# A change to a kernel

A Trainium2 kernel in raw Bass for eight cores. Each change is traced through the code before it is run; then its result is given, and at the end why.

## The inputs

The reference program's inputs, by name, type and shape, before any split over the cores:

~~~text
L0_attn_x: float32 [8, 512, 128]
L0_attn_w_qkv: float32 [384, 128]
L0_attn_w_proj: float32 [128, 128]
L0_attn_b_proj: float32 [128]
L0_ffn_Wr: float32 [128, 8]
L0_ffn_br: float32 [8]
L0_ffn_W1: float32 [8, 128, 128]
L0_ffn_b1: float32 [8, 128]
L0_ffn_W2: float32 [8, 128, 128]
L0_ffn_b2: float32 [8, 128]
L1_attn_Wq: float32 [128, 128]
L1_attn_bq: float32 [128]
L1_attn_Wk: float32 [128, 128]
L1_attn_bk: float32 [128]
L1_attn_Wv: float32 [128, 128]
L1_attn_bv: float32 [128]
L1_attn_Wo: float32 [128, 128]
L1_attn_bo: float32 [128]
L1_ffn_w_gate: float32 [352, 128]
L1_ffn_w_up: float32 [352, 128]
L1_ffn_w_down: float32 [128, 352]
~~~

## The kernel

This version passes the check below. Parts that the changes do not touch are left out, as marked.

~~~python
from contextlib import ExitStack
import concourse.bass as bass
from concourse import mybir
CORES = 8
P = 128
T, D = 512, 128
NT = T // P
H, DH = 16, 8
HG = 4
G = H // HG
E = 8
CAP = CORES * T // E
I = 352
IP = 384
IC = IP // P
BLOCK = 16
U = H * NT
LAG = 26
PVLAG = 2
LAST_LAG, LAST_PVLAG = 16, 8
HALF = T // 2
PAIR = 2
S_RING, RING = 2, 3
P_RING = 4
ROWS = 64
# ... lines 26 to 35 left out
EPS = 1e-5
# ... lines 37 to 42 left out
OWN, LAST = 0, CORES
UNITS = range(CORES + 1)
START = [n * U for n in range(CORES)] + [(CORES + 3) * U]
ATTENTION = [(at + 16 * g, (kind, g)) for g in range(G) for at, kind in ((15, "negsplit"), (19, "neg"))]
# ... lines 47 to 52 stand in the diff
    (56, "o"), (58, "osum"), (60, "oscale"))] + [(84, ("open",)), (88, ("oback",)), (90, ("proj",)), (90, ("again",)), (91, ("rest",))]
# ... lines 54 to 57 left out
PREPARE_BESIDE = [
    (-74, ("load",)), (-60, ("stats", 0)), (-58, ("ln", 0)), (-44, ("xT", 0)), (-40, ("q", 0)), (-36, ("q", 1)),
# ... lines 60 to 67 stand in the diff
                (144, ("equal",)), (146, ("rank",)), (148, ("argmax",)), (150, ("tally",))]
EXPERTS = [(138, ("gate",)), (140, ("xg",)), (144, ("maskT",)), (144, ("xgT",))]
# ... lines 70 to 82 stand in the diff
    (92, ("xmax", 0)), (93, ("fqx", 0)), (94, ("fmx", 0)), (95, ("xmax", 1)), (96, ("fqx", 1)), (97, ("fmx", 1)),
    (110, ("xqT", 0)), (111, ("silu", 0)), (111, ("up", 0)), (112, ("silu", 1)), (112, ("up", 1)), (113, ("xqT", 1)),
    (114, ("hid", 0)), (115, ("hid", 1)),
    (116, ("hmax", 0)), (117, ("silu", 2)), (117, ("up", 2)), (118, ("hscale", 0)), (119, ("silu", 3)),
    (119, ("up", 3)), (120, ("hrec", 0)), (121, ("hid", 2)), (122, ("hlow", 0)), (123, ("fqh", 0)), (124, ("hid", 3)),
    (125, ("hmax", 1)), (126, ("hmagic", 0)), (127, ("fmh", 0)), (128, ("hscale", 1)), (129, ("hrec", 1)),
# ... lines 89 to 103 stand in the diff
           (130, ("warm", 5, "hrec1")), (131, ("warm", 5, "hv1")), (133, ("warm", 5, "hm1"))],
}
def halved(kind, unit):
    return OWN < unit < LAST if kind in ("q", "k", "v") else kind == "proj" and unit < LAST - 1
# ... lines 108 to 113 left out
def pieces_of(unit):
    if unit == OWN + 1:
        return sorted([(-START[unit] - 32, ("load",))] + ATTENTION + PROJECT_BESIDE + PREPARE_BESIDE[1:]
                      + ROUTE_BESIDE, key=lambda s: s[0])
# ... lines 118 to 124 stand in the diff
SCHEDULE = sorted(((START[unit] + at, piece, unit) for unit in UNITS for at, piece in pieces_of(unit)),
                  key=lambda s: s[0])
STEPS = range(SCHEDULE[0][0], SCHEDULE[-1][0] + 1)
# ... lines 128 to 134 stand in the diff
    for unit in UNITS:
# ... lines 136 to 139 left out
    for unit in UNITS:
# ... lines 141 to 150 left out
    for unit in UNITS:
# ... lines 152 to 162 left out
    of, turn, wide = {}, 0, 0
    for step in STEPS:
        at = turned_at(step)
# ... lines 166 to 169 left out
        for piece, unit in AT_STEP[step]:
# ... lines 171 to 181 left out
BANK = banks()
SOURCE = {("h", 0, 0): ("xgT",), ("y", 0, 0): ("h", E - 1, 1), ("silu", 0): ("xqT", 0), ("silu", 2): ("xqT", 1), ("down", 0): ("hqT", 1),
          ("down", 1): ("hqT", NT - 1), ("logits",): ("xT", 2)}
# ... lines 185 to 190 left out
def layer_of(unit):
    return int(unit == LAST)
# ... lines 193 to 195 left out
        at = summed_at(step - 2 * half)
# ... lines 197 to 203 left out
def vector_reads_at(step):
    def late(at, piece, unit):
        if piece[0] not in ("proj", "logits") or tile_at(at, 0) is None:
            return 0
        return 4 if piece[0] == "logits" and logits_turned(unit) else 2
    return [(step - n, piece, unit) for n in (4, 2, 0) for piece, unit in AT_STEP.get(step - n, [])
# ... lines 210 to 216 stand in the diff
    return OWN < unit < LAST - 1
def ordinals():
    n, of = {}, {}
# ... lines 220 to 222 left out
    for step in STEPS:
# ... lines 224 to 229 left out
        for unit, block, cols in columns_at(step):
            if cols.stop == T:
                event("block", unit, block)
        for piece, unit in AT_STEP[step]:
# ... lines 234 to 242 left out
def upto(kind, *at):
    return ORDINAL[(kind,) + at] + 1
def times(piece, unit):
    return ORDINAL[("piece", piece), unit] + 1
def fills(piece, unit):
    return ORDINAL[("fill", BANK[piece, unit]), piece, unit] + 1
def two_layers(nc, x, wq0, wk0, wv0, wp0, bp0, wr, br, w1, b1, w2, b2,
               wq1, bq1, wk1, bk1, wv1, bv1, wo1, bo1, wg, wu, wd, earlier, out):
    with ExitStack() as ctx:
        def sb(name, shape, dt=F32):
            return ctx.enter_context(nc.sbuf_tensor(name, shape, dt))
        def sem(name):
            return ctx.enter_context(nc.semaphore(name))
        ident = sb("ident", [P, P])
        identb = sb("identb", [P, P], BF16)
        upto_here = sb("upto_here", [P, P], BF16)
        before = sb("before", [P, P], BF16)
        onesb = sb("onesb", [P, P], BF16)
        iota8 = sb("iota8", [P, NT, E], I32)
        power = sb("power", [P, NT])
# ... lines 263 to 265 left out
        wqk_in = [[sb(f"w{n}{l}_in", [P, P]) for n in "qk"] for l in range(2)]
        wqk = [[sb(f"w{n}{l}", [P, P]) for n in "qk"] for l in range(2)]
        wv = [sb(f"wv{l}", [P, P]) for l in range(2)]
        wo = [sb(f"wo{l}", [P, P]) for l in range(2)]
        bo = [sb(f"bo{l}", [P, P]) for l in range(2)]
        bqk1 = sb("bqk1", [P, 2])
        bq1s = sb("bq1s", [P, 1])
# ... lines 273 to 276 left out
        br_sb = sb("br_sb", [P, E])
        earlier_sb = sb("earlier_sb", [P, CORES])
# ... lines 279 to 284 left out
        wamax, wscale, wrec = (sb(f"w{n}", [P, 3, IP // BLOCK]) for n in ("amax", "scale", "rec"))
# ... lines 286 to 298 left out
        oT = sb("oT", [P, T])
        qk_f = sb("qk_f", [P, 2, T])
        qk_rest = sb("qk_rest", [P, 2, T])
        parts = sb("parts", [P, 2 * 3, T], BF16)
        x0 = x2 = sb("x_before", [P, NT, D])
        x1 = x3 = sb("x_after", [P, NT, D])
# ... lines 305 to 310 stand in the diff
        rstd = sb("rstd", [P, 4, NT])
        xc = xq = sb("xc", [P, NT, D])
        xg = sb("xg", [P, NT, D])
        xgT = sb("xgT", [P, T])
        xn = sb("xn", [P, NT, D])
        xT = sb("xT", [P, T])
        xT_routed = sb("xT_routed", [P, T])
        logitT = sb("logitT", [P, P])
        logit_wide = sb("logit_wide", [P, NT, SQUARE])
        logit = logit_wide[:, :, 0:E]
        behind = sb("behind", [P, NT, E])
        top = sb("top", [P, NT])
        equal = sb("equal", [P, NT, E])
        rank = sb("rank", [P, NT, E])
        first = sb("first", [P, NT])
        mask = sb("mask", [P, NT, E])
        own_mask = sb("own_mask", [P, NT, E])
        own_maskb = sb("own_maskb", [P, NT, E], BF16)
        tally = sb("tally", [P, NT, E])
        tallyb = sb("tallyb", [P, NT, E], BF16)
# ... lines 331 to 335 left out
        taken = sb("taken", [P, NT])
# ... lines 337 to 342 left out
        silu2, hm, y_out, hq = (free[:, at:at + n * w].rearrange("p (n w) -> p n w", n=n)
                                for at, n, w in ((0, NT, I), (NT * I, NT, I), (2 * NT * I, NT, D),
# ... lines 345 to 354 stand in the diff
        half_square = sb("half_square", [P, NT])
# ... lines 356 to 358 left out
        raw, wval, wmagic = (sb(name, [P, 3, IP])[:] for name in ("raw", "wval", "wmagic"))
        wgrid = wval
# ... lines 361 to 364 left out
        ps_side = [bank(f"ps_ring{n}")[:] for n in range(RING)]
# ... lines 366 to 371 left out
        qkv_weights_in = sem("qkv_weights_in")
        raw_in = sem("raw_in")
        bo_in = sem("bo_in")
        weights_in = [sem(f"weights_in{n}") for n in range(2)]
# ... lines 376 to 379 left out
        w_ready = sem("w_ready")
# ... lines 381 to 389 left out
        stats_ready = sem("stats_ready")
# ... lines 391 to 398 left out
        copied = [sem(f"copied{n}") for n in range(BANKS)]
        var_ready = sem("var_ready")
        rstd_ready = [sem(f"rstd_ready{n}") for n in range(4)]
        xn_ready = [sem(f"xn_ready{n}") for n in range(4)]
        parts_ready = [sem(f"parts_ready_{n}") for n in "qk"]
        qk_rows = [[sem(f"qk_rows{s}{g}") for g in range(G)] for s in range(2)]
        placed = [sem(f"placed{l}") for l in range(2)]
        xb_ready = sem("xb_ready")
        shifted_ready = sem("shifted_ready")
        expl_ready = sem("expl_ready")
        mask_ready = sem("mask_ready")
# ... lines 410 to 416 stand in the diff
        xrec_ready = sem("xrec_ready")
# ... lines 418 to 430 left out
        SCALE = (float(DH) ** -0.5, float(D) ** -0.5)
        N_FIRST, N_CONSTS = 3, 6
        raw_loads = [(n, c, w[P * c:min(P * (c + 1), I), :]) for n, w in ((0, wg), (1, wu)) for c in range(IC)]
        qkv_loads = [(wqk_in[0][0], wq0), (wqk_in[0][1], wk0), (wv[0], wv0)]
        loads = [[(dst[:], src) for dst, src in of] for of in (
            ((wo[0], wp0), (wr_sb, wr), (br_sb, br.partition_broadcast(P)), (earlier_sb, earlier.partition_broadcast(P)),
             (w1_sb, w1), (w2_sb, w2), (b1_sb, b1)),
            ((wqk_in[1][0], wk1), (wqk_in[1][1], wq1), (wv[1], wv1), (wo[1], wo1),
             (bo[1], bo1.partition_broadcast(P)), (bv1_sb, bv1.partition_broadcast(P))))]
# ... lines 440 to 446 left out
        def by_group(w, g):
            return w.rearrange("k (d g b a) -> k g a d b", g=G, b=2, a=2)[:, g]
# ... lines 449 to 456 left out
        def bcast(m, n):
            return m.unsqueeze(len(m.shape)).to_broadcast(list(m.shape) + [n])
        def blocks(m, d):
            return m.rearrange("p t (b k) -> p t b k", k=BLOCK)
        def wait_copied(engine, piece, unit):
            engine.wait_ge(copied[BANK[piece, unit]], fills(piece, unit))
# ... lines 463 to 465 left out
        def wait_filled(engine, piece, unit):
            engine.wait_ge(filled[BANK[piece, unit]], fills(piece, unit))
# ... lines 468 to 487 left out
        def split_in_three(engine, op, part, src, rest, done, first=True):
# ... lines 489 to 503 left out
        def elementwise(engine, op, step, piece, unit):
# ... lines 505 to 508 left out
            if kind == "ln":
                n = piece[1]
                if op is nc.vector:
                    engine.wait_ge(rstd_ready[n], times(piece, unit))
                    for t in range(NT):
                        last = op.tensor_scalar(xn[:, t, :], norm_of(n, unit)[:, t, :], moments[:, n, t, 0:1],
# ... lines 515 to 520 stand in the diff
                last.then_inc(xn_ready[n], 1)
            if kind in ("qsplit", "ksplit"):
# ... lines 523 to 536 left out
            if kind == "xb":
                if unit == 0:
                    engine.wait_ge(bo_in, 16)
                if unit == LAST:
                    engine.wait_ge(weights_in[1], 16 * len(loads[1]))
# ... lines 542 to 547 stand in the diff
            if kind == "xg":
                engine.wait_ge(gate_ready, 1)
                op.tensor_tensor(xg[:], xn[:], bcast(gate[:], D), ALU.mult).then_inc(xg_ready, 1)
# ... lines 551 to 644 left out
        def _(pool):
# ... lines 646 to 682 left out
            for step in STEPS:
                for piece, unit in AT_STEP[step]:
# ... lines 685 to 694 left out
                    if kind == "negsplit":
# ... lines 696 to 701 left out
                        neg = negmax[:, unit % 2, first:last].rearrange("p (h t a) -> p a h t", a=2, t=NT)
                        split_in_three(pool, gp, lambda n: negparts_by_part[:, n, :, hs], neg, negrest[:, :, hs],
                                       negparts_ready)
                    if kind == "place":
# ... lines 706 to 719 stand in the diff
                        gp.tensor_scalar(var_eps[:, 3, :], sumsq[:], 1.0 / D, EPS, ALU.mult, ALU.add)
                        pool.drain()
                        gp.tensor_tensor(rstd[:, 3, :], var_eps[:, 3, :], power[:], ALU.pow)
                        pool.drain()
# ... lines 724 to 728 left out
                        gp.memset(hq[:, :, I:IP], 0.0).then_inc(hq_padded, 1)
                    if kind == "wval":
                        pool.wait_ge(w_scaled, 1)
# ... lines 732 to 744 stand in the diff
                        elementwise(pool, gp, step, piece, unit)
# ... lines 746 to 748 left out
        def _(act):
# ... lines 750 to 755 left out
            for step in STEPS:
# ... lines 757 to 765 left out
                for piece, unit in AT_STEP[step]:
# ... lines 767 to 770 left out
                    if kind == "neg":
# ... lines 772 to 774 left out
                        sc.activation(negT[sent, :], ps[sent, 0:P // 2].bitcast(BF16), ACT.Copy)\
                          .then_inc(ps_copied, 1)
                    if kind == "xqT":
                        tokens = slice(HALF * piece[1], HALF * (piece[1] + 1))
# ... lines 779 to 790 stand in the diff
                          .then_inc(copied[bank], 1)
                    if kind in ("xT", "xgT"):
                        dst = xgT if kind == "xgT" else xT_routed if piece == ("xT", 2) else xT
                        wait_filled(act, piece, unit)
                        sc.activation(dst[:], ps[:], ACT.Copy).then_inc(ps_copied, 1)
# ... lines 796 to 802 stand in the diff
                        if scalar_rounds(step, unit):
                            sc.activation(parts[:, 3 * j, :], ps[:], ACT.Identity, bias=bias, scale=scale)\
                              .then_inc(parts_ready[j], 1)
                        if unit != OWN:
# ... lines 807 to 812 stand in the diff
                        wait_filled(act, piece, unit)
                        sc.activation(vx[unit % 2][:, tiles_of(piece), :, 0:DH],
                                      ps[:].rearrange("p (t h j) -> p t h j", t=NT, j=DH)[:, tiles_of(piece)],
                                      ACT.Copy).then_inc(ps_copied, 1)
# ... lines 817 to 851 left out
        def _(pe):
            te = nc.tensor
            pe.wait_ge(consts_ready, N_FIRST)
            def wait_side_free(step, piece, unit):
                wait_bank_free(pe, piece, unit)
# ... lines 857 to 863 stand in the diff
                for t in tiles:
                    last = te.transpose(ps[:, P * t:P * (t + 1)], src(t), ident[:])
                last.then_inc(ps_filled, 1)
# ... lines 867 to 869 left out
            def event(name, unit):
# ... lines 871 to 881 stand in the diff
                    "hamax0": (hamax_ready, 1), "hamax1": (hamax_ready, 2),
                    "hrec0": (hrec_ready, 1), "hrec1": (hrec_ready, 2), "hv1": (hv_ready, 2), "hm1": (hm_ready, 2),
                }[name]
            for step in STEPS:
# ... lines 886 to 941 left out
                        last.then_inc(block_done, 1)
# ... lines 943 to 949 stand in the diff
                            wait_copied(pe, ("turned", U - 1), unit if step > START[unit] else unit - 1)
                        pe.wait_ge(*event(piece[2], unit))
                        keep_warm(piece[1])
                    if kind == "neg":
                        pe.wait_ge(negparts_ready, 3 * upto("neg", unit, piece[1]))
# ... lines 955 to 971 stand in the diff
                        for t in range(NT):
                            last = te.matmul(ps[:, P * t:P * (t + 1)], oT[:, P * t:P * (t + 1)], wo[1][:],
                                             start=False, stop=(t == NT - 1))
                        last.then_inc(ps_filled, 1)
                    elif kind == "proj":
                        if unit == 0:
                            pe.wait_ge(weights_in[0], 16 * len(loads[0]))
                        pe.wait_ge(oT_ready, unit + 1)
                        for t in range(NT)[tiles_of(piece)]:
                            last = te.matmul(ps[:, P * t:P * (t + 1)], oT[:, P * t:P * (t + 1)], wo[layer][:],
# ... lines 982 to 988 stand in the diff
                            pe.wait_ge(placed[layer], 1)
                        te.matmul(ps[:, tokens_of(piece)], wqk[layer]["qk".index(kind)][:], xT[:, tokens_of(piece)],
                                  start=True, stop=True)\
                          .then_inc(ps_filled, 1)
# ... lines 993 to 1000 left out
                    if kind == "logits" and logits_turned(unit):
# ... lines 1002 to 1004 left out
                        last.then_inc(ps_filled, 1)
                    elif kind == "logits":
                        for t in range(NT):
                            last = te.matmul(ps[:, E * t:E * (t + 1)], xT_routed[:, P * t:P * (t + 1)], wr_sb[:],
# ... lines 1009 to 1022 stand in the diff
                        pe.wait_ge(consts_ready, N_CONSTS)
                        for t in range(NT):
                            last = te.transpose(ps[0:E, P * t:P * (t + 1)], own_mask[:, t, :], ident[:])
                        last.then_inc(ps_filled, 1)
# ... lines 1027 to 1057 left out
                    if kind == "down":
# ... lines 1059 to 1062 left out
                                                 start=(c == 0), stop=(c == IC - 1))
# ... lines 1064 to 1070 stand in the diff
                                                ident[0:rows, 0:rows])
                        last.then_inc(ps_filled, 1)
        @block.vector
        def _(dve):
# ... lines 1075 to 1096 left out
            for step in STEPS:
# ... lines 1098 to 1103 left out
                for at, piece, unit in vector_reads_at(step):
# ... lines 1105 to 1136 left out
                    if kind == "oscale":
# ... lines 1138 to 1140 left out
                        ve.tensor_tensor(o_sb[:, :, values].rearrange("p b (n d) -> p b n d", n=WITH),
                                         pv_turned[:, :, 0:WITH * DH].rearrange("p b (n d) -> p b n d", n=WITH),
                                         bcast(rsum[:], DH), ALU.mult).then_inc(o_scaled, 1)
# ... lines 1144 to 1150 stand in the diff
                        ts = tiles_of(piece)
                        ve.tensor_tensor(after[:, ts, :], ps[:].rearrange("p (t d) -> p t d", t=NT)[:, ts, :],
                                         xb[slot][:, ts, :], ALU.add)\
                          .then_inc(ps_copied, 1)
# ... lines 1155 to 1159 left out
                    if kind == "logits":
                        if unit == OWN:
                            dve.wait_ge(weights_in[0], 16 * len(loads[0]))
                        if logits_turned(unit):
# ... lines 1164 to 1169 stand in the diff
                                             br_sb[:].unsqueeze(1).to_broadcast([P, NT, E]), ALU.add)\
                              .then_inc(ps_copied, 1)
# ... lines 1172 to 1192 left out
                    if kind == "tally":
                        dve.wait_ge(where_ready, unit + 1)
                        chosen = bcast(first[:], E)
                        if unit == OWN:
                            ve.tensor_tensor(own_mask[:], behind[:], chosen, ALU.is_equal)
                            ve.tensor_tensor(own_maskb[:], behind[:], chosen, ALU.is_equal).then_inc(mask_ready, 1)
# ... lines 1199 to 1209 stand in the diff
                        dve.drain()
                        ve.reciprocal(gate[:], esum[:]).then_inc(gate_ready, 1)
                    if kind == "count":
                        wait_filled(dve, piece, unit)
                        ve.scalar_tensor_tensor(out=keep[:], in0=ps[:, 0:NT * E].rearrange("p (t e) -> p t e", t=NT),
                                                scalar=float(CAP), in1=own_mask[:], op0=ALU.is_lt, op1=ALU.mult)\
# ... lines 1216 to 1226 stand in the diff
                        ps, ps_copied = ps_side[BANK[("y", t, a), unit]], copied[BANK[("y", t, a), unit]]
                        if a == 0:
                            ve.tensor_scalar(routed[:, t, :], ps[:, 0:D], gate[:, t:t + 1], None, ALU.mult)\
                              .then_inc(ps_copied, 1)
                        else:
                            dve.drain()
                            ve.scalar_tensor_tensor(out=routed[:, t, :], in0=ps[:, 0:D], scalar=gate[:, t:t + 1],
# ... lines 1234 to 1251 stand in the diff
                        wait_filled(dve, ("proj",), unit)
# ... lines 1253 to 1342 left out
    for core in range(CORES):
# ... lines 1344 to 1353 left out
~~~

## The check

Each version is built for the chip and then run in the instruction-level simulator with its race detector on. The run must end, and the outputs must be finite and agree with the reference within bounds. A version can fail by a data race, a semaphore race, a deadlock, NaN or inf, wrong values, a read of memory that it has not written, or a refusal by the build. The simulator fills memory that was never written with NaN and refuses most reads of bytes that still belong to an earlier tile. The race detector takes semaphore waits and drains, with what follows from them, as order. Queue order serves between TensorE's matmuls and transposes, except in the row-tile case below; on another engine it does not order a compute instruction's write after an earlier compute instruction's read, whatever the distance. It also counts as data races, when nothing orders them, two engines on one PSUM bank and 32-partition quadrant, reads included; two matmuls from different row tiles of one tiling mode into one bank and quadrant; and two Pool instructions in which different Q7 cores both read or both write the same 16 partitions, the cores being counted from each operand's start partition. A wait on an engine's compute instruction covers its earlier compute instructions. Most reads of SBUF or PSUM bytes last written under another tensor's name are refused, padding included.

## Change 1, to the kernel above

~~~diff
--- before.py
+++ after.py
@@ -47,6 +47,8 @@
 ATTENTION += [(at + 16 * (WITH * f + WITH - 1), (kind, f)) for f in range(G // WITH) for at, kind in (
     (44, "o"), (46, "osum"), (48, "oscale"))] + [(98, ("oback",))]
 PROJECT = [(100, ("proj",))]
+PROJECT_LAST = [(94, ("open",)), (100, ("proj",)), (101, ("projT",)), (101, ("square",)), (102, ("deviation",)),
+                (103, ("copyT",))]
 PROJECT_BESIDE = [(104, ("proj", 0)), (108, ("proj", 1))]
 ATTENTION_LAST = [(at + 8 * q, (kind, q)) for q in range(H // PAIR) for at, kind in ((7, "negsplit"), (11, "neg"))]
 ATTENTION_LAST += [(at + 26 * f, (kind, f)) for f in range(G // WITH) for at, kind in (
@@ -60,8 +62,7 @@
     (-32, ("qsplit",)), (-32, ("k", 0)), (-28, ("k", 1)), (-24, ("ksplit",)), (-14, ("xb",)), (-8, ("v", 0)),
     (-4, ("v", 1)), (-11, ("rows", 0)), (-5, ("rows", 1)), (7, ("rows", 2)), (21, ("rows", 3)),
 ]
-ROUTE = [(102, ("stats", 2)), (104, ("ln", 2)), (113, ("xT", 2)), (117, ("logits",)), (119, ("top",)),
-         (121, ("equal",)), (123, ("rank",)), (125, ("argmax",)), (127, ("tally",))]
+ROUTE = [(117, ("logits",)), (119, ("top",)), (121, ("equal",)), (123, ("rank",)), (125, ("argmax",)), (127, ("tally",))]
 ROUTE_OWN = [(112, ("stats", 2)), (114, ("ln", 2)), (128, ("xT", 2)), (132, ("logits",)), (135, ("top",)),
              (137, ("equal",)), (139, ("rank",)), (141, ("argmax",)), (143, ("tally",))]
 ROUTE_BESIDE = [(112, ("stats", 2)), (114, ("ln", 2)), (128, ("xT", 2)), (136, ("logits",)), (141, ("top",)),
@@ -70,13 +71,16 @@
 HSTEP = ([2 * U + at for at in (48, 52)] + [n * U + at for n in (3, 4) for at in (4, 12, 16, 48, 52)]
          + [5 * U + at for at in (4, 12, 16, 48)])
 EXPERTS += [(at, ("h", n // 2, n % 2)) for n, at in enumerate(HSTEP)]
-YSTEP = {(t, a): (5 * U + 52, 6 * U + 12, 6 * U + 48, 6 * U + 52)[2 * t + a] if t < 2 else (LAST - 1) * U + 101
+YSTEP = {(t, a): (5 * U + 52, 6 * U + 12, 6 * U + 48, 6 * U + 52)[2 * t + a] if t < 2 else (LAST - 1) * U + (69, 75, 80, 85)[2 * t + a - 4]
          for t in range(NT) for a in range(2)}
 EXPERTS += [(at, ("y", *n)) for n, at in YSTEP.items()]
-EXPERTS += [(at + (13 if n[0] > 1 else 3), ("gated", *n)) for n, at in YSTEP.items()]
+EXPERTS += [(at + 3, ("gated", *n)) for n, at in YSTEP.items()] + [(60, ("centre", 0))]
+BOTH = START[LAST - 1] - START[LAST]
 PREPARE_LAST = [
-    (-60, ("count",)), (-59, ("x2",)), (-43, ("stats", 1)), (-42, ("ln", 1)), (-38, ("xT", 1)), (-36, ("k",)),
-    (-35, ("q",)), (-34, ("qsplit",)), (-34, ("ksplit",)), (-31, ("v",)), (-30, ("xb",)), (-32, ("xbc",)),
+    (BOTH + 88, ("full",)), (BOTH + 88, ("stats", 1)), (BOTH + 89, ("ln", 1)), (BOTH + 90, ("forms",)),
+    (-60, ("count",)), (-59, ("choose",)), (-38, ("xT", 1)), (-36, ("k",)), (-35, ("q",)),
+    (-34, ("remain", 1)), (-34, ("remain", 0)), (-34, ("middle", 1)), (-34, ("low", 1)), (-34, ("middle", 0)),
+    (-34, ("low", 0)), (-31, ("v",)), (-30, ("x2",)), (-30, ("xb",)), (-29, ("xbc",)),
 ] + [(-33, ("rows", g)) for g in range(G)] + [(-46, ("zeros",))]
 GATED = [
     (92, ("square",)), (93, ("factors",)),
@@ -89,15 +93,15 @@
     (130, ("hlow", 1)), (131, ("fqh", 1)), (132, ("hmagic", 1)), (133, ("fmh", 1)), (134, ("hqT", 0)),
     (135, ("hqT", 1)), (137, ("hqT", 2)), (138, ("hqT", 3)), (139, ("down", 0)), (140, ("down", 1)),
 ]
-WEIGHTS = [(82, ("centre",)), (65, ("wscale",)), (67, ("wval",)), (78, ("wmagic",)), (80, ("wround",)), (103, ("wT", 0)), (118, ("wT", 1)),
-           (122, ("wT", 2))]
+WEIGHTS = [(82, ("centre", 1)), (65, ("wscale",)), (67, ("wval",)), (78, ("wmagic",))]
+WEIGHTS += [(START[LAST] - START[LAST - 1] + at + 8 * n, (kind, n)) for kind, at in (("wround", 8), ("wT", 17))
+            for n in range(3)]
 LATER = [(22, ("loads", 0)), (38, ("loads", 1)), (U + 6, ("biases", 0)), (2 * U + 6, ("biases", 1)),
          (3 * U + 6, ("biases", 2)), (4 * U + 6, ("biases", 3)), (5 * U + 6, ("raw",)), (5 * U + 40, ("place",))]
 WARM = {
     OWN: [(-57, ("warm", 12, "consts")), (-23, ("warm", 16, "v"))],
-    LAST - 1: [(99, ("warm", 5, "turned")), (112, ("warm", 4, "rstd2")), (114, ("warm", 3, "xn2")),
-               (118, ("warm", 5, "logits"))],
-    LAST: [(-59, ("warm", 7, "count")), (-43, ("warm", 5, "stats1")), (-39, ("warm", 4, "rstd1")),
+    LAST - 1: [(118, ("warm", 5, "logits"))],
+    LAST: [(-59, ("warm", 4, "count")),
            (-32, ("warm", 8, "first_q")), (-29, ("warm", 6, "first_v")),
            (94, ("warm", 5, "xrec0")), (95, ("warm", 7, "xm0")),
            (120, ("warm", 5, "hamax0")), (123, ("warm", 5, "hrec0")), (125, ("warm", 5, "hamax1")),
@@ -118,7 +122,7 @@
     beside = [(-50 - 2 * int(s[1][0] == "stats"), s[1]) if unit == OWN + 3 and s[1] in (("stats", 0), ("ln", 0)) else s
               for s in PREPARE_BESIDE]
     return ((ATTENTION_LAST if unit == LAST else ATTENTION)
-            + ([] if unit == LAST else PROJECT_BESIDE if halved("proj", unit) else PROJECT)
+            + ([] if unit == LAST else PROJECT_BESIDE if halved("proj", unit) else PROJECT_LAST if unit == LAST - 1 else PROJECT)
             + (PREPARE_LAST + GATED if unit == LAST else PREPARE if unit == OWN else beside)
             + ([] if unit == LAST else ROUTE_OWN if unit == OWN else ROUTE if unit == LAST - 1 else ROUTE_BESIDE)
             + (EXPERTS + LATER if unit == OWN else []) + (WEIGHTS if unit == LAST - 1 else []) + WARM.get(unit, []))
@@ -128,7 +132,7 @@
 AT_STEP = {step: [] for step in STEPS}
 for _at, _piece, _unit in SCHEDULE:
     AT_STEP[_at].append((_piece, _unit))
-FILLING = ("neg", "proj", "again", "rest", "xT", "q", "k", "v", "logits", "count", "maskT", "xgT", "h", "y", "xqT",
+FILLING = ("neg", "proj", "projT", "again", "rest", "xT", "q", "k", "v", "logits", "count", "maskT", "xgT", "h", "y", "xqT",
            "silu", "up", "hqT", "down", "wT")
 BANKS = RING + S_RING * PAIR
 def tile_at(step, lag):
@@ -210,7 +214,7 @@
             if late(step - n, piece, unit) == n]
 def vector_does(step, piece, unit):
     return (tile_at(step, 0) is None and (step > 0 or unit == OWN)
-            and (piece, unit) not in ((("xb",), OWN), (("ksplit",), LAST), (("fqh", 0), LAST), (("fmh", 0), LAST)))
+            and (piece, unit) not in ((("xb",), OWN), (("fqh", 0), LAST), (("fmh", 0), LAST)))
 def scalar_rounds(step, unit):
     return tile_at(step, 0) is None and (step > 0 or unit == OWN)
 def logits_turned(unit):
@@ -305,6 +309,7 @@
         x1_own = sb("x_after_own", [P, NT, D])
         routed = sb("routed", [P, NT, D])
         xb = [sb(f"xb{s}", [P, NT, D]) for s in range(2)]
+        squares = sb("squares", [P, T])
         stats = sb("stats", [P, NT, 6])
         moments = sb("moments", [P, 4, NT, 2])
         var_eps = sb("var_eps", [P, 4, NT])
@@ -345,10 +350,12 @@
                                                  (2 * NT * I + T, NT, IP)))
         hid, hqT = (hidden[:, at:at + n * w].rearrange("p (n w) -> p n w", n=n)
                     for at, n, w in ((0, NT, I), (NT * I, NT, IP)))
-        wo_c = sb("wo_c", [P, P])
-        bo_c = sb("bo_c", [P, P])
+        wo_c = [sb(f"wo_c{l}", [P, P]) for l in range(2)]
+        bo_c = [sb(f"bo_c{l}", [P, P]) for l in range(2)]
         means_in = sb("means_in", [P, 2, 6])
         means = sb("means", [P, 2, 2])
+        own_norm = sb("own_norm", [P, 2, NT])
+        mean_of = sb("mean_of", [P, 2, NT])
         xbc = sb("xbc", [P, NT, D])
         sumsq = sb("sumsq", [P, NT])
         half_rstd = sb("half_rstd", [P, NT])
@@ -410,7 +417,9 @@
         tally_ready = sem("tally_ready")
         gate_ready = sem("gate_ready")
         xg_ready = sem("xg_ready")
-        centred = sem("centred")
+        centred = [sem(f"centred{l}") for l in range(2)]
+        form_chosen = sem("form_chosen")
+        x2_ready = sem("x2_ready")
         xbc_ready = sem("xbc_ready")
         half_rstd_ready = sem("half_rstd_ready")
         factors_ready = sem("factors_ready")
@@ -515,6 +524,9 @@
                                                 rstd[:, n, t:t + 1], ALU.subtract, ALU.mult)
                 else:
                     engine.drain()
+                    if n == 2 and unit == OWN:
+                        for m, of in enumerate((moments[:, 2, :, 0], rstd[:, 2, :])):
+                            op.tensor_scalar(own_norm[:, m, :], of, 1.0, 0.0, ALU.mult, ALU.add)
                     op.tensor_tensor(xc[:], norm_of(n, unit)[:], bcast(moments[:, n, :, 0], D), ALU.subtract)
                     engine.drain()
                     last = op.tensor_tensor(xn[:], xc[:], bcast(rstd[:, n, :], D), ALU.mult)
@@ -542,6 +554,13 @@
                 if unit >= 2:
                     wait_all_copied(engine, "proj", unit - 2)
                 layer = layer_of(unit)
+                if unit == LAST - 1:
+                    engine.wait_ge(centred[0], 3)
+                    op.tensor_tensor(xb[unit % 2][:], x0[:], bcast(moments[:, 0, :, 0], D), ALU.subtract)
+                    engine.drain()
+                    op.tensor_tensor(xb[unit % 2][:], xb[unit % 2][:],
+                                     bo_c[0][:].unsqueeze(1).to_broadcast([P, NT, D]), ALU.add).then_inc(xb_ready, 1)
+                    return
                 op.tensor_tensor(xb[unit % 2][:], norm_of(layer, unit)[:],
                                  bo[layer][:].unsqueeze(1).to_broadcast([P, NT, D]), ALU.add)\
                   .then_inc(xb_ready, 1)
@@ -706,14 +725,26 @@
                         pool.wait_ge(weights_in[1], 16 * len(loads[1]))
                         for j in range(2):
                             for g in range(G):
-                                last = gp.tensor_copy(wqk[1][j][:, 32 * g:32 * (g + 1)], by_group(wqk_in[1][j], g))
+                                last = gp.tensor_scalar(wqk[1][j][:, 32 * g:32 * (g + 1)], by_group(wqk_in[1][j], g),
+                                                        (SCALE[1], 1.0)[j], 0.0, ALU.mult, ALU.add)
                         last.then_inc(placed[1], 1)
+                    if kind == "deviation":
+                        wait_copied(pool, ("proj",), unit)
+                        gp.tensor_scalar(var_eps[:, 2, :], sumsq[:], 1.0 / D, EPS, ALU.mult, ALU.add)
+                        pool.drain()
+                        gp.tensor_tensor(rstd[:, 2, :], var_eps[:, 2, :], power[:], ALU.pow).then_inc(rstd_ready[2], 1)
                     if kind == "xbc":
-                        pool.wait_ge(centred, 3)
-                        pool.wait_ge(var_ready, upto("var", LAST, 1))
-                        gp.tensor_tensor(xbc[:], x2[:], bcast(moments[:, 1, :, 0], D), ALU.subtract)
+                        pool.wait_ge(x2_ready, 1)
+                        pool.wait_ge(centred[1], 3)
+                        gp.tensor_tensor(mean_of[:, 0, :], moments[:, 1, :, 0], own_norm[:, 0, :], ALU.subtract)
                         pool.drain()
-                        gp.tensor_tensor(xbc[:], xbc[:], bo_c[:].unsqueeze(1).to_broadcast([P, NT, D]), ALU.add)\
+                        gp.tensor_tensor(mean_of[:, 1, :], mean_of[:, 0, :], taken[:], ALU.mult)
+                        pool.drain()
+                        gp.tensor_tensor(mean_of[:, 0, :], mean_of[:, 1, :], own_norm[:, 0, :], ALU.add)
+                        pool.drain()
+                        gp.tensor_tensor(xbc[:], x2[:], bcast(mean_of[:, 0, :], D), ALU.subtract)
+                        pool.drain()
+                        gp.tensor_tensor(xbc[:], xbc[:], bo_c[1][:].unsqueeze(1).to_broadcast([P, NT, D]), ALU.add)\
                           .then_inc(xbc_ready, 1)
                     if kind == "factors":
                         wait_copied(pool, ("again",), unit)
@@ -732,13 +763,14 @@
                         gp.tensor_tensor(blocks(wval, IP), blocks(raw, IP), bcast(wrec[:], BLOCK), ALU.mult)\
                           .then_inc(w_valued, 1)
                     if kind == "wround":
+                        of = slice(piece[1], piece[1] + 1)
                         pool.wait_ge(w_magic, 1)
-                        gp.tensor_tensor(wval, wval, wmagic, ALU.add)
+                        gp.tensor_tensor(wval[:, of], wval[:, of], wmagic[:, of], ALU.add)
                         pool.drain()
-                        gp.tensor_tensor(wval, wval, wmagic, ALU.subtract)
+                        gp.tensor_tensor(wval[:, of], wval[:, of], wmagic[:, of], ALU.subtract)
                         pool.drain()
-                        gp.tensor_tensor(blocks(wgrid, IP), blocks(wval, IP), bcast(wscale[:], BLOCK), ALU.mult)\
-                          .then_inc(w_ready, 1)
+                        gp.tensor_tensor(blocks(wgrid[:, of], IP), blocks(wval[:, of], IP), bcast(wscale[:, of], BLOCK),
+                                         ALU.mult).then_inc(w_ready, 1)
                     if (piece, unit) == (("xb",), OWN):
                         pool.wait_ge(xn_ready[0], 1)
                     if not vector_does(step, piece, unit):
@@ -779,12 +811,14 @@
                         wait_filled(act, piece, unit)
                         sc.activation(xT[:, tokens], ps[:, tokens], ACT.Copy).then_inc(ps_copied, 1)
                     if kind == "square":
-                        bank = BANK[("again",), unit]
-                        wait_filled(act, ("again",), unit)
+                        of = ("again",) if unit == LAST else ("proj",)
+                        bank = BANK[of, unit]
+                        wait_filled(act, of, unit)
                         for t in range(NT):
-                            last = sc.activation(xg[:, t, :], ps_side[bank][:, P * t:P * (t + 1)], ACT.Square,
-                                                 accum_out=sumsq[:, t:t + 1])
+                            last = sc.activation(squares[:, P * t:P * (t + 1)], ps_side[bank][:, P * t:P * (t + 1)],
+                                                 ACT.Square, accum_out=sumsq[:, t:t + 1])
                         last.then_inc(copied[bank], 1)
+                    if kind == "square" and unit == LAST:
                         wait_filled(act, ("rest",), unit)
                         bank = BANK[("rest",), unit]
                         sc.activation(x3[:].rearrange("p t d -> p (t d)"), ps_side[bank][:], ACT.Copy)\
@@ -796,7 +830,7 @@
                     if kind in ("q", "k"):
                         layer, j = layer_of(unit), "qk".index(kind)
                         wait_filled(act, piece, unit)
-                        scale = SCALE[layer] if j == 0 else 1.0
+                        scale = SCALE[0] if j == layer == 0 else 1.0
                         if layer == 1 and j == 0:
                             act.wait_ge(bias_scaled, 1)
                         bias = 0.0 if layer == 0 else bq1s[:] if j == 0 else bqk1[:, 1:2]
@@ -807,6 +841,10 @@
                             tokens = tokens_of(piece)
                             sc.activation(qk_f[:, j, tokens], ps[:, tokens], ACT.Identity, bias=bias, scale=scale)\
                               .then_inc(ps_copied, 1)
+                    if kind == "middle":
+                        j = piece[1]
+                        wait_copied(act, ("qk"[j],), unit)
+                        sc.activation(parts[:, 3 * j + 1, :], qk_rest[:, j, :], ACT.Copy).then_inc(parts_ready[j], 1)
                     if kind == "v" and unit != LAST:
                         if unit < 2:
                             act.wait_ge(rows_fixed, unit + 1)
@@ -857,7 +895,8 @@
                 if BANK[piece, unit] >= RING and unit > OWN:
                     done = upto("pair", unit if unit == LAST and step > START[LAST] else LAST - 1, U // PAIR - 1)
                     pe.wait_ge(max_done, done)
-                source = ("xT", layer_of(unit)) if piece[0] in ("q", "k", "v") else SOURCE.get(piece)
+                source = (("xT", layer_of(unit)) if piece[0] in ("q", "k", "v") else
+                          ("projT",) if (piece, unit) == (("logits",), LAST - 1) else SOURCE.get(piece))
                 if source and BANK[source, unit] != BANK[piece, unit]:
                     wait_copied(pe, source, unit)
             def turn(ps, ps_filled, src, tiles=range(NT)):
@@ -871,11 +910,9 @@
                 return {
                     "consts": (consts_ready, N_FIRST),
                     "turned": (pv_read, upto("o", unit, G // WITH - 1)),
-                    "v": (qkv_weights_in, 16 * len(qkv_loads)), "xn2": (xn_ready[2], LAST),
-                    "rstd1": (rstd_ready[1], 1), "rstd2": (rstd_ready[2], LAST),
+                    "v": (qkv_weights_in, 16 * len(qkv_loads)),
                     "first_q": (parts_ready[0], 3 * LAST + 1),
                     "first_v": (copied[BANK[("v",), LAST]], fills(("v",), LAST)),
-                    "stats1": (stats_ready, upto("var", LAST, 1)),
                     "logits": (copied[BANK[("logits",), LAST - 1]], fills(("logits",), LAST - 1)),
                     "count": (copied[BANK[("count",), LAST]], fills(("count",), LAST)),
                     "xrec0": (xrec_ready, 1), "xm0": (xm_ready, 1),
@@ -943,7 +980,8 @@
                 for piece, unit in AT_STEP[step]:
                     kind, side, layer = piece[0], BANK.get((piece, unit), 0), layer_of(unit)
                     ps, ps_filled = ps_side[side], filled[side]
-                    if kind in FILLING and (piece, unit) not in ((("proj",), LAST), (("again",), LAST)):
+                    if kind in FILLING and (piece, unit) not in ((("proj",), LAST), (("again",), LAST), (("proj",), LAST - 1),
+                                                                   (("projT",), LAST - 1)):
                         wait_side_free(step, piece, unit)
                     if kind == "warm":
                         if unit > OWN:
@@ -955,17 +993,27 @@
                         te.transpose(ps[:, 0:P // 2].bitcast(BF16),
                                      negparts[:], identb[:]).then_inc(ps_filled, 1)
                     if kind == "open":
-                        pe.wait_ge(xbc_ready, 1)
-                        for of in (("proj",), ("again",)):
+                        pe.wait_ge(*((xbc_ready, 1) if unit == LAST else (xb_ready, unit + 1)))
+                        if unit == LAST - 1:
+                            wait_side_free(step, ("proj",), unit)
+                            te.matmul(ps_side[BANK[("proj",), unit]][:], ident[:],
+                                      xb[unit % 2][:].rearrange("p t d -> p (t d)"), start=True, stop=False)
+                            wait_side_free(step, ("projT",), unit)
+                            for t in range(NT):
+                                te.matmul(ps_side[BANK[("projT",), unit]][:, P * t:P * (t + 1)],
+                                          xb[unit % 2][:, t, :], ident[:], start=(t == 0), stop=False)
+                        for of in (("proj",), ("again",)) if unit == LAST else ():
                             wait_side_free(step, of, unit)
                             te.matmul(ps_side[BANK[of, unit]][:], ident[:], xbc[:].rearrange("p t d -> p (t d)"),
                                       start=True, stop=False)
-                    if kind in ("proj", "again") and unit == LAST:
+                    if kind in ("proj", "again") and unit >= LAST - 1:
                         pe.wait_ge(oT_ready, unit + 1)
                         for t in range(NT):
-                            last = te.matmul(ps[:, P * t:P * (t + 1)], oT[:, P * t:P * (t + 1)], wo_c[:],
+                            last = te.matmul(ps[:, P * t:P * (t + 1)], oT[:, P * t:P * (t + 1)], wo_c[layer][:],
                                              start=False, stop=(t == NT - 1))
                         last.then_inc(ps_filled, 1)
+                    elif kind == "projT":
+                        te.matmul(ps[:], wo_c[layer][:], oT[:], start=False, stop=True).then_inc(ps_filled, 1)
                     elif kind == "rest":
                         pe.wait_ge(xb_ready, unit + 1)
                         te.matmul(ps[:], ident[:], xb[unit % 2][:].rearrange("p t d -> p (t d)"), start=True, stop=False)
@@ -982,7 +1030,7 @@
                                              start=True, stop=True)
                         last.then_inc(ps_filled, 1)
                     if kind == "xT":
-                        pe.wait_ge(xn_ready[piece[1]], times(piece, unit))
+                        pe.wait_ge(*((form_chosen, 1) if unit == LAST else (xn_ready[piece[1]], times(piece, unit))))
                         turn(ps, ps_filled, lambda t: xn[:, t, :])
                     if kind in ("q", "k"):
                         if unit in (OWN, LAST):
@@ -1009,14 +1057,15 @@
                                              start=True, stop=True)
                         last.then_inc(ps_filled, 1)
                     if kind == "count":
-                        pe.wait_ge(tally_ready, 1)
                         for t in range(NT):
                             for of in range(NT):
                                 te.matmul(ps[:, E * t:E * (t + 1)], (upto_here if of <= t else before)[:],
-                                          own_maskb[:, of, :], start=(of == 0), stop=False)
-                            for of in range(NT):
-                                last = te.matmul(ps[:, E * t:E * (t + 1)], onesb[:], tallyb[:, of, :], start=False,
-                                                 stop=(of == NT - 1))
+                                          own_maskb[:, of, :], start=(t == of == 0), stop=False)
+                        pe.wait_ge(tally_ready, 1)
+                        for of in range(NT):
+                            last = te.matmul(ps[:, 0:NT * E].rearrange("p (t e) -> p t e", t=NT), onesb[:],
+                                             tallyb[:, of, :].unsqueeze(1).to_broadcast([P, NT, E]),
+                                             start=False, stop=(of == NT - 1))
                         last.then_inc(ps_filled, 1)
                     if kind == "maskT":
                         pe.wait_ge(mask_ready, 1)
@@ -1064,7 +1113,7 @@
                         last.then_inc(ps_filled, 1)
                     if kind == "wT":
                         n = piece[1]
-                        pe.wait_ge(w_ready, 1)
+                        pe.wait_ge(w_ready, n + 1)
                         for c in range(IC):
                             rows = P if n == 2 else min(P, I - P * c)
                             last = te.transpose(ps[:, P * c:P * c + rows], wgrid[0:rows, n, P * c:P * (c + 1)],
@@ -1144,7 +1193,11 @@
                     if kind == "oback":
                         dve.wait_ge(o_scaled, upto("o", unit, G // WITH - 1))
                         ve.transpose(oT[:], o_sb[:].rearrange("p b j -> p (b j)")).then_inc(oT_ready, 1)
-                    if kind == "proj" and unit != LAST:
+                    if kind == "copyT":
+                        wait_filled(dve, ("projT",), unit)
+                        bank = BANK[("projT",), unit]
+                        ve.tensor_copy(xT_routed[:], ps_side[bank][:]).then_inc(copied[bank], 1)
+                    if kind == "proj" and unit < LAST - 1:
                         wait_filled(dve, piece, unit)
                         dve.wait_ge(xb_ready, unit + 1)
                         after = x1_own if unit == OWN else x1
@@ -1164,6 +1217,14 @@
                             wait_copied(dve, piece, unit)
                             ve.transpose(logit_wide[:].rearrange("p t e -> p (t e)"), logitT[:])\
                               .then_inc(logits_ready, 1)
+                        elif unit == LAST - 1:
+                            wait_filled(dve, piece, unit)
+                            dve.wait_ge(rstd_ready[2], unit + 1)
+                            ve.tensor_tensor(logit, ps[:, 0:NT * E].rearrange("p (t e) -> p t e", t=NT),
+                                             bcast(rstd[:, 2, :], E), ALU.mult)
+                            dve.drain()
+                            ve.tensor_tensor(logit, logit, br_sb[:].unsqueeze(1).to_broadcast([P, NT, E]), ALU.add)\
+                              .then_inc(ps_copied, 1)
                         else:
                             wait_filled(dve, piece, unit)
                             ve.tensor_tensor(logit, ps[:, 0:NT * E].rearrange("p (t e) -> p t e", t=NT),
@@ -1199,11 +1260,11 @@
                         else:
                             ve.tensor_tensor(mask[:], behind[:], chosen, ALU.is_equal)
                             dve.drain()
-                            ve.scalar_tensor_tensor(out=tally[:], in0=mask[:], scalar=earlier_sb[:, unit:unit + 1],
-                                                    in1=tally[:], op0=ALU.mult, op1=ALU.add)
-                        if unit == LAST - 1:
-                            dve.drain()
-                            ve.tensor_copy(tallyb[:], tally[:]).then_inc(tally_ready, 1)
+                            last = ve.scalar_tensor_tensor(out=(tallyb if unit == LAST - 1 else tally)[:], in0=mask[:],
+                                                           scalar=earlier_sb[:, unit:unit + 1], in1=tally[:],
+                                                           op0=ALU.mult, op1=ALU.add)
+                            if unit == LAST - 1:
+                                last.then_inc(tally_ready, 1)
                     if kind == "gate":
                         dve.wait_ge(expl_ready, 1)
                         ve.tensor_reduce(esum[:], expl[:], X, ALU.add)
@@ -1216,11 +1277,41 @@
                           .then_inc(ps_copied, 1)
                         dve.drain()
                         ve.tensor_reduce(taken[:], keep[:], X, ALU.add)
-                    if kind == "x2":
+                    if kind == "full":
+                        dve.drain()
+                        ve.tensor_tensor(x2[:], x1_own[:], routed[:], ALU.add)
+                    if kind == "forms":
+                        dve.wait_ge(xn_ready[2], 1)
+                        for t in range(NT):
+                            ve.tensor_scalar(xg[:, t, :], x1_own[:, t, :], own_norm[:, 0, t:t + 1],
+                                             own_norm[:, 1, t:t + 1], ALU.subtract, ALU.mult)
+                        dve.wait_ge(xn_ready[1], 1)
+                        dve.drain()
+                        ve.tensor_tensor(xc[:], xn[:], xg[:], ALU.subtract)
+                    if kind == "choose":
                         dve.drain()
                         for t in range(NT):
-                            ve.scalar_tensor_tensor(out=x2[:, t, :], in0=routed[:, t, :], scalar=taken[:, t:t + 1],
-                                                    in1=x1_own[:, t, :], op0=ALU.mult, op1=ALU.add)
+                            last = ve.scalar_tensor_tensor(out=xn[:, t, :], in0=xc[:, t, :], scalar=taken[:, t:t + 1],
+                                                           in1=xg[:, t, :], op0=ALU.mult, op1=ALU.add)
+                        last.then_inc(form_chosen, 1)
+                    if kind == "x2":
+                        for t in range(NT):
+                            last = ve.scalar_tensor_tensor(out=x2[:, t, :], in0=routed[:, t, :],
+                                                           scalar=taken[:, t:t + 1], in1=x1_own[:, t, :],
+                                                           op0=ALU.mult, op1=ALU.add)
+                        last.then_inc(x2_ready, 1)
+                    if kind == "remain":
+                        j = piece[1]
+                        bank = BANK[("qk"[j],), unit]
+                        dve.wait_ge(parts_ready[j], 3 * unit + 1)
+                        ve.scalar_tensor_tensor(out=qk_rest[:, j, :], in0=ps_side[bank],
+                                                scalar=bq1s[:] if j == 0 else bqk1[:, 1:2], in1=parts[:, 3 * j, :],
+                                                op0=ALU.add, op1=ALU.subtract).then_inc(copied[bank], 1)
+                    if kind == "low":
+                        j = piece[1]
+                        dve.wait_ge(parts_ready[j], 3 * unit + 2)
+                        ve.tensor_tensor(parts[:, 3 * j + 2, :], qk_rest[:, j, :], parts[:, 3 * j + 1, :],
+                                         ALU.subtract).then_inc(parts_ready[j], 1)
                     if kind == "gated":
                         t, a = piece[1:]
                         wait_filled(dve, ("y", t, a), unit)
@@ -1234,18 +1325,21 @@
                                                     in1=routed[:, t, :], op0=ALU.mult, op1=ALU.add)\
                               .then_inc(ps_copied, 1)
                     if kind == "centre":
-                        dve.wait_ge(weights_in[1], 16 * len(loads[1]))
-                        for n, of in enumerate((wo[1], bo[1])):
+                        l = piece[1]
+                        dve.wait_ge(weights_in[l], 16 * len(loads[l]))
+                        if l == 0:
+                            dve.wait_ge(bo_in, 16)
+                        for n, of in enumerate((wo[l], bo[l])):
                             last = ve.bn_stats(means_in[:, n, :], of[:])
-                        last.then_inc(centred, 1)
-                        dve.wait_ge(centred, 1)
+                        last.then_inc(centred[l], 1)
+                        dve.wait_ge(centred[l], 1)
                         for n in range(2):
                             last = ve.bn_aggr(means[:, n, :], means_in[:, n, :])
-                        last.then_inc(centred, 1)
-                        dve.wait_ge(centred, 2)
-                        for n, (to, of) in enumerate(((wo_c, wo[1]), (bo_c, bo[1]))):
+                        last.then_inc(centred[l], 1)
+                        dve.wait_ge(centred[l], 2)
+                        for n, (to, of) in enumerate(((wo_c[l], wo[l]), (bo_c[l], bo[l]))):
                             last = ve.tensor_scalar(to[:], of[:], means[:, n, 0:1], None, ALU.subtract)
-                        last.then_inc(centred, 1)
+                        last.then_inc(centred[l], 1)
                     if kind in ("xmax", "fqx", "fmx"):
                         ts, of = slice(2 * piece[1], 2 * piece[1] + 2), slice(16 * piece[1], 16 * (piece[1] + 1))
                     if kind == "xmax":
~~~

### Trace

1. Hunks in order.
- Tables: `PROJECT_LAST` is added. `ROUTE` loses stats, ln and xT 2. `YSTEP` moves for t≥2, and `centre` gets 0 and 1. `PREPARE_LAST` gains full, forms, choose, remain, middle and low. `wround` becomes three pieces, and the three `wT` pieces move. Warms are trimmed.
- `FILLING` gains projT. `vector_does` loses the ksplit exception.
- Buffers: squares, two `wo_c`/`bo_c`, own_norm, mean_of. Semaphores: `centred` (2), form_chosen, x2_ready.
- elementwise: own_norm in ln 2, and a centred `xb` for unit 7.
- Pool: scaled place, deviation, a longer xbc, sliced wround.
- Scalar: square into `squares`, the q scale, middle.
- TensorE: open/proj/projT for unit 7, form_chosen, the count order, `w_ready` n+1.
- Vector: copyT, scaled logits, tallyb, full, forms, choose, x2, remain, low, centre.

2. Steps. U=64, START[7]=448, START[8]=704, BOTH=-256. The y pieces for t≥2 stand at 517, 523, 528, 533, and their gated pieces at 520, 526, 531, 536. `full` stands at 536. Can it precede gated(3,1)? The sort is stable and unit 0 comes first, and `full` opens with `dve.drain()`. Closed.

3. `full` writes x2, which is `x_before`, the bytes of x0. Is unit 7's xb on Pool (step 434) still reading x0? Pool's negsplit for unit 7 (463) follows it on Pool. Its result reaches PE through `negparts_ready`, and Vector's unit 7 "o" at 508 depends on the scores behind it. The wait covers Pool's earlier instructions. Closed as far as the printed lines carry the chain; the "o" wait itself is left out.

4. ln 1 at 537 writes xn on Vector. The last earlier reader is PE's xT 2 of unit 6 at 512. Vector's logits of unit 6 (fill at 520, read at most four steps later) wait on a product that needs that transpose. The same chain frees `xT_routed` for copyT at 551 and xc for forms at 538.

5. own_norm is written only in the non-Vector branch. ln 2 of OWN is at step 114. If a tile is processed there, as eight units of 64 steps imply, `vector_does` is false and Pool takes it (`tile_at` itself is left out). The writes precede the xn increment on Pool, and forms waits `xn_ready[2]` ≥ 1. Closed.

6. Unit 7's projection. `open` starts proj's bank with start=True. The four projT seeds use start=(t==0), then `projT` adds with start=False, N=512. The first flag clears the bank's bits and the other three column ranges overwrite, as the Trainium skill's PSUM page states. projT needs oT, and PE's proj before it waits `oT_ready` ≥ 8. `square` waits proj filled and increments copied, and `deviation` waits on that. `rstd_ready[2]` receives units 0 to 6 plus this one, 8 in all, and logits wait for `unit + 1` = 8. The sum (x0 − mean) + bo_c + o·wo_c is the centred x1. Closed.

7. `count`: own_maskb is now read before `tally_ready`. PE's maskT at 144 waited `mask_ready` ≥ 1 and N_CONSTS, and the own_maskb write carries that increment. start is true only at t==of==0, so later columns find clear bits. The broadcast operand has 32 columns for a [P,4,8] output. Closed.

8. `centre`: each `centred[l]` gets 1, 2, 3. means_in is rewritten at 530 after the waits of l=0. `wround` increments `w_ready` three times, and wT n waits n+1. Both hold.

9. `xbc` waits x2_ready and drains between its dependent steps. `xb` of LAST, at 674 directly behind `x2`, runs on Vector. The printed lines show only waits on weights_in[1] and on proj of unit 6. Does anything order its read of x2 after the writes just issued? The Trainium skill's VectorE page says the pipeline DRAIN does not make a same-engine read-after-write safe. The head of elementwise (505 to 508) is left out, so this stays a suspicion.

10. q and k of LAST, at 669 and 668. Scalar, after `wait_filled`, runs `sc.activation(parts[:, 3 * j, :], ps[:], ...)` with `.then_inc(parts_ready[j], 1)`. Directly behind it stands the unchanged `if unit != OWN:`. Its body is `sc.activation(qk_f[:, j, tokens], ps[:, tokens], ...)` with `.then_inc(ps_copied, 1)`. Unit 8 is not OWN, so this second read of the bank still runs and still increments copied[bank].

11. `remain` 1 at 670 on Vector: `dve.wait_ge(parts_ready[j], 3 * unit + 1)`, which is 25. Units 0 to 7 give 24, so the first Scalar activation makes 25. Then `in0=ps_side[bank]` reads the same bank on all partitions. Does the wait cover the qk_f activation? No: it is the instruction after the one carrying the increment, and a wait covers earlier instructions only. Could another wait order the two? Nothing in `remain` waits on copied. For k, Vector might reach `remain` late, yet no semaphore says so. For q the same pair repeats with j=0. Vector's read and Scalar's second read of one bank and quadrant are unordered. The Trainium skill's PSUM page lists ScalarE read against VectorE read as a collision, and the check counts reads.

12. Consequences in the same place. `remain` adds a second increment to copied[bank] for one fill. `middle` waits `wait_copied(act, ("qk"[j],), unit)`, whose value is `fills`. Scalar's own qk_f copy already meets it, so `middle` can read `qk_rest[:, j, :]` before `remain` writes it. That is an unordered read and write in SBUF, and also a wait that different increments can meet. Later waits on those banks would be one too lenient.

13. `low` waits `parts_ready[j]` ≥ 26, which is `middle`'s increment, so it inherits the early read. The new operands are legal: `remain` has one PSUM tensor input, and its bf16 part lies in SBUF.

14. Weighing. The bank shared by Scalar's qk_f copy and Vector's `remain` is unordered on every schedule and comes first in the LAST preparation, ahead of `middle`'s early wait. The double increment is a semaphore race beside it, but it is met when `middle` waits, after the first unordered read. The x2-to-xb pair is later and less certain. The forecast is a data race report on the PSUM bank of k or q.

Verdict before the run: it fails with a data race (chance of passing: 7 in 100).

### Result

The version failed with a data race.

~~~text
PsumBankConflict: PSUM bank conflict (core 0): DVE READ(ps_ring2) and the earlier Activation READ(ps_ring2) both use PSUM bank 7, partitions 0-31, and nothing orders them: the earlier instruction is Activation instruction #645 and engine DVE is only synchronized with Activation instructions through #644.
Prior Instruction I-3235 : ACT Activation out=[dt.float32@qk_f_set+512:[[1024, 128], [1, 512]]] in=[dt.float32@ps_ring2_set:[[512, 128], [1, 512]], dt.float32@bqk1_set+1:[[2, 128], [1, 1]], 1, 0] func=ActivationFunctionType.Identity  update:S[copied2]++1
Current Instruction I-8394 : DVE TensorScalarPtr wait:S[parts_ready_k]>=25 out=[dt.float32@qk_rest_set+512:[[1024, 128], [1, 512]]] in=[dt.float32@ps_ring2_set:[[512, 128], [1, 512]], dt.float32@bqk1_set+1:[[2, 128], [1, 1]], dt.bfloat16@parts_set+1536:[[3072, 128], [1, 512]]] op0=AluOpType.add reverse0=False op1=AluOpType.subtract reverse1=False apply_transpose=False is_tensor_scalar_addr=False is_scalar_tensor_tensor=True is_tensor_tensor_scan=False negate_second_output=False  update:S[copied2]++1
~~~

## Trying a fix

Steps 10 to 12: Activation #645 is the qk_f copy of k for `LAST`, one past #644, which `parts_ready_k` >= 25 covers; both readers increment `copied2`. `remain` should be the only second reader. Step 9's printed x2-to-xb gap also gets its missing wait.

~~~diff
--- before.py
+++ after.py
@@ -555,4 +555,6 @@
                     wait_all_copied(engine, "proj", unit - 2)
                 layer = layer_of(unit)
+                if unit == LAST:
+                    engine.wait_ge(x2_ready, 1)
                 if unit == LAST - 1:
                     engine.wait_ge(centred[0], 3)
@@ -838,5 +840,5 @@
                             sc.activation(parts[:, 3 * j, :], ps[:], ACT.Identity, bias=bias, scale=scale)\
                               .then_inc(parts_ready[j], 1)
-                        if unit != OWN:
+                        if OWN < unit < LAST:
                             tokens = tokens_of(piece)
                             sc.activation(qk_f[:, j, tokens], ps[:, tokens], ACT.Identity, bias=bias, scale=scale)\
~~~

For `LAST` only the rounding and `remain` read each bank, ordered by `parts_ready`; `copied` gains one count per fill, so `middle` waits for `remain`. The split no longer needs `qk_f`, though a left-out reader could. `x2` stands before `xb` in the schedule, so its wait should be met; a different left-out order on Vector would deadlock. What follows `remain` in the large change is not yet exercised by a run, which keeps the chance moderate. Chance of passing: 72 in 100.

The patched version passed the check.

The run confirms that `if OWN < unit < LAST:` cures the conflict; it was not run on a chip. The added `engine.wait_ge(x2_ready, 1)` makes `xb` of `LAST` wait for `x2` to finish. No run tested it alone. "missing wait" was a guess at the left-out head of `elementwise`: it may be more order than needed. No printed line shows another place with the same slip.

## Why change 1 failed

The rule that decides it is that two engines may not use one PSUM bank and quadrant unordered, reads against reads included. It stands in the check. In the first kernel no `remain` existed to read the bank on Vector, so in the printed lines Scalar's two reads there had only each other, on one engine.

A run on a chip could go wrong: by the PSUM page named in step 11, ScalarE reads and VectorE reads that collide raise an error and mostly return wrong data when they overlap in time. Whether these two overlap there was not run.

The trace in hindsight. The forecast was right, and steps 10 and 11 decided it. Step 14 left the bank open as "k or q", which is true but could have been narrowed: `k` stands at step 668 and `q` at 669, and `("remain", 1)` precedes `("remain", 0)`, so k comes first. Steps 3, 5 and 9 leaned on left-out lines. The double increment of step 12 shows in the updates of both instructions; its early `middle` follows from the code but was not reported, and the patched version closes it by dropping the extra copy. The doubt in step 9 was not settled by the failing run, which had reported an earlier fault, and the patched version ran with the added wait.

To carry over. When a new piece makes another engine read a PSUM bank, list every instruction on another engine that uses that bank and quadrant and check that each is ordered before or after the new read, and that the bank's `copied` semaphore still gains exactly the counts that its waits expect.
